# A change to a kernel

A Trainium2 kernel in Tile for eight cores. Each change is traced through the code before it is run; then its result is given, and at the end why.

## The inputs

From the reference program:

~~~python
kernel_name = 'mk_seq_postln_d1_jaxref_r8_5f2724'
_drawn_inputs = setup_float32
def setup_float32(seed: int=0):
    np.random.seed(seed)
    _w = jnp.asarray
    def _L0_attn_setup():
        import jax, jax.numpy as jnp
        import numpy as np
        D_MODEL = 128
        N_HEADS = 16
        HEAD_DIM = D_MODEL // N_HEADS
        key = jax.random.key(0)
        ks = jax.random.split(key, 5)
        x = jax.random.normal(ks[0], (2, 256, D_MODEL), dtype=jnp.float32)
        s_in = 1.0 / np.sqrt(D_MODEL)
        qkv_w = jax.random.uniform(ks[1], (3 * D_MODEL, D_MODEL), jnp.float32, -s_in, s_in)
        qkv_b = jax.random.uniform(ks[2], (3 * D_MODEL,), jnp.float32, -s_in, s_in)
        out_w = jax.random.uniform(ks[3], (D_MODEL, D_MODEL), jnp.float32, -s_in, s_in)
        out_b = jax.random.uniform(ks[4], (D_MODEL,), jnp.float32, -s_in, s_in)
        return {'x': x, 'qkv_w': qkv_w, 'qkv_b': qkv_b, 'out_w': out_w, 'out_b': out_b}
    _L0_attn_in = _L0_attn_setup()
    def _L0_ffn_setup():
        import jax, jax.numpy as jnp
        import numpy as np
        E = 8
        TOPK = 2
        def _moe_forward(x, Wg, W1, W2, W3):
            B, S, D = x.shape
            xt = x.reshape(-1, D)
            T = xt.shape[0]
            logits = xt @ Wg.T
            scores = jax.nn.softmax(logits, axis=-1)
            w, idx = jax.lax.top_k(scores, TOPK)
            w = w / (w.sum(axis=-1, keepdims=True) + 1e-20)
            cw = jnp.zeros((T, E), xt.dtype).at[jnp.arange(T)[:, None], idx].add(w)
            h = jax.nn.silu(jnp.einsum('td,ehd->teh', xt, W1)) * jnp.einsum('td,ehd->teh', xt, W3)
            out = jnp.einsum('teh,edh->ted', h, W2)
            y = jnp.einsum('te,ted->td', cw, out)
            return y.reshape(B, S, D)
        key = jax.random.key(0)
        k0, k1, k2, k3, k4 = jax.random.split(key, 5)
        B, S, D, H = (1, 256, 128, 352)
        scale = 0.02
        x = jax.random.normal(k0, (B, S, D), jnp.float32)
        Wg = jax.random.normal(k1, (E, D), jnp.float32) * scale
        W1 = jax.random.normal(k2, (E, H, D), jnp.float32) * scale
        W2 = jax.random.normal(k3, (E, D, H), jnp.float32) * scale
        W3 = jax.random.normal(k4, (E, H, D), jnp.float32) * scale
        return {'x': x, 'Wg': Wg, 'W1': W1, 'W2': W2, 'W3': W3}
    _L0_ffn_in = _L0_ffn_setup()
    _d = {'L0_attn_x': _L0_attn_in['x'], 'L0_attn_qkv_w': _L0_attn_in['qkv_w'], 'L0_attn_qkv_b': _L0_attn_in['qkv_b'], 'L0_attn_out_w': _L0_attn_in['out_w'], 'L0_attn_out_b': _L0_attn_in['out_b'], 'L0_ffn_Wg': _L0_ffn_in['Wg'], 'L0_ffn_W1': _L0_ffn_in['W1'], 'L0_ffn_W2': _L0_ffn_in['W2'], 'L0_ffn_W3': _L0_ffn_in['W3']}
    _x0 = _d['L0_attn_x']
    _d['L0_attn_x'] = jax.random.normal(jax.random.fold_in(jax.random.key(0), 1), (32, 256, 128), dtype=_x0.dtype)
    del _x0
    return _d
def setup_float32(seed=0):
    import zlib
    import numpy as np
    out = dict(_drawn_inputs(seed))
    spreads = {}
    factors = {'L0_ffn_Wg': 8.0, 'L0_ffn_W1': 8.0, 'L0_ffn_W2': 8.0, 'L0_ffn_W3': 8.0}
    for name, (base, spread) in spreads.items():
        noise = np.random.default_rng([zlib.crc32(name.encode()), seed]).standard_normal(out[name].shape)
        drawn = base * np.exp(spread * noise) if base else spread * noise
        out[name] = jnp.asarray(drawn.astype(out[name].dtype))
    for name, factor in factors.items():
        out[name] = (out[name] * factor).astype(out[name].dtype)
    return out
def setup_inputs():
    return {k: jnp.asarray(v).astype(jnp.bfloat16) for k, v in setup_float32(0).items()}
~~~

## The kernel

This version passes the check below.

~~~python
import numpy as np
import ml_dtypes
import concourse.bass as bass
from concourse import mybir
from contextlib import ExitStack
F32 = mybir.dt.float32
BF = mybir.dt.bfloat16
I32 = mybir.dt.int32
U32 = mybir.dt.uint32
ACT = mybir.ActivationFunctionType
ALU = mybir.AluOpType
AX = mybir.AxisListType
ET = mybir.EngineType
NB = 4
S = 256
T = NB * S
D = 128
H = 16
E = 8
HID = 352
NF = E * HID // 128
SCALE = 1.0 / float(np.sqrt(8.0))
SAFE = 60.0
NS = 5
PATHB = (1, 4, 6, 9)
YLAG = 4
EPS = 1e-5
def input_shard_spec():
    return {"L0_attn_x": (("core_a", "core_b", "hbm"), None, None)}
def _consts():
    p = np.arange(128)
    cf = np.zeros((128, 48), np.float32)
    for j in range(4):
        cf[:, j] = (p % 32) // 8 == j
        cf[:, 4 + j] = ((p % 32) // 8 == (j + 1) % 4) & (p % 8 == 0)
    cf[:, 8] = EPS
    cf[:, 16:32] = (p[:, None] // 8 == np.arange(16)[None, :])
    cf[:, 32:40] = np.arange(8)[None, :]
    cf[:, 40:48] = np.arange(8)[None, :]
    cb = np.zeros((128, 256), np.float32)
    cb[:, :128] = np.eye(128)
    cb[:, 128:] = np.eye(128) - 1.0 / 128
    neg = np.where(p[None, :] > p[:, None], np.float32(-3e38), np.float32(0)).astype(np.float32)
    return cf, cb.astype(ml_dtypes.bfloat16), neg
def kernel(tc, ins, outs):
    nc = tc.nc
    with ExitStack() as es:
        _body(tc, nc, es, ins, outs[0])
def _body(tc, nc, es, ins, out):
    x = ins["L0_attn_x"][:, :, :].flatten_outer_dims()
    cf_np, cb_np, neg_np = _consts()
    cf_d = nc.inline_tensor(cf_np, name="cf_d")
    cb_d = nc.inline_tensor(cb_np, name="cb_d")
    neg_d = nc.inline_tensor(neg_np, name="neg_d")
    sb = es.enter_context(tc.tile_pool(name="sb", bufs=1))
    wk = es.enter_context(tc.tile_pool(name="wk", bufs=2))
    psm = es.enter_context(tc.tile_pool(name="psm", bufs=1, space=bass.MemoryType.PSUM))
    psa_cm = tc.tile_pool(name="psa", bufs=2, space=bass.MemoryType.PSUM)
    psa = psa_cm.__enter__()
    def big():
        return psa.tile([128, 2, 512], F32, name="big", tag="big", bufs=2)
    turn = [0, 0, True]
    def slot(tag, i, shape, dt):
        turn[i] += 1
        if turn[2] and turn[i] % 2 == 0:
            return psa.tile(shape, dt, name=tag + "b", tag=tag + "b", bufs=1)
        return psm.tile(shape, dt, name=tag, tag=tag, bufs=1)
    def misc(shape, dt=F32):
        return slot("misc", 0, shape, dt)
    def acc(shape):
        return slot("acc", 1, shape, F32)
    kept = {}
    def pt(name, b, shape, dt):
        if (name, b) not in kept:
            kept[name, b] = sb.tile(shape, dt, name="%s%d" % (name, b))
        return kept[name, b]
    xT = sb.tile([128, T], BF, name="xT")
    qkvn = sb.tile([128, 3, 128], BF, name="qkvn")
    cb = sb.tile([128, 256], BF, name="cb")
    cf = sb.tile([128, 48], F32, name="cf")
    bqkv = sb.tile([128, 3], BF, name="bqkv")
    wo = sb.tile([128, 128], BF, name="wo")
    wg = sb.tile([8, 128], BF, name="wg")
    bo = sb.tile([128, 1], BF, name="bo")
    w1t = sb.tile([128, E * HID], BF, name="w1t")
    w3t = sb.tile([128, E * HID], BF, name="w3t")
    w2n = sb.tile([128, E, HID], BF, name="w2n")
    w2t = sb.tile([128, NF, 128], BF, name="w2t")
    neg = sb.tile([128, 128], F32, name="neg")
    nc.sync.dma_start_transpose(xT[:, None, :], x)
    nc.scalar.dma_start(out=cb[:], in_=cb_d[:, :])
    nc.scalar.dma_start(out=qkvn[:], in_=ins["L0_attn_qkv_w"][:, :].rearrange("(c p) d -> p c d", p=128))
    nc.gpsimd.dma_start(out=cf[:], in_=cf_d[:, :])
    nc.gpsimd.dma_start(out=bqkv[:], in_=ins["L0_attn_qkv_b"][:].rearrange("(c p) -> p c", p=128))
    nc.sync.dma_start(out=wo[:], in_=ins["L0_attn_out_w"][:, :])
    nc.sync.dma_start(out=wg[:], in_=ins["L0_ffn_Wg"][:, :])
    nc.sync.dma_start(out=bo[:], in_=ins["L0_attn_out_b"][:].rearrange("(p c) -> p c", c=1))
    nc.sync.dma_start_transpose(w1t[:, None, :], ins["L0_ffn_W1"][:, :, :].flatten_outer_dims())
    nc.sync.dma_start_transpose(w3t[:, None, :], ins["L0_ffn_W3"][:, :, :].flatten_outer_dims())
    nc.sync.dma_start(out=w2n[:], in_=ins["L0_ffn_W2"][:, :, :].rearrange("e d h -> d e h"))
    nc.sync.dma_start(out=neg[:], in_=neg_d[:, :])
    nc.sync.dma_start_transpose(w2t[:], w2n[:].rearrange("d e h -> d (e h)"))
    ident = cb[:, 0:128]
    QK = sb.tile([128, NB, 2, S], BF, name="QK")
    Qp = sb.tile([128, 4, T], BF, name="Qp")
    SQ = sb.tile([128, NB, 2, S], BF, name="SQ")
    CG = sb.tile([128, 144], BF, name="CG")
    WO2 = sb.tile([128, 144], BF, name="WO2")
    brow = sb.tile([1, 144], BF, name="brow")
    flag = sb.tile([1, 1], I32, name="flag")
    qkvT = sb.tile([128, 3, 128], BF, name="qkvT")
    warm = sb.tile([1, 8], F32, name="warm")
    dummy = sb.tile([128, 512], BF, name="dummy")
    ones1 = sb.tile([1, 128], BF, name="ones1")
    VV = sb.tile([128, 4 * NB, 8, 18], BF, name="VV")
    mask = sb.tile([128, 64], BF, name="mask")
    nmask = sb.tile([128, 64], BF, name="nmask")
    hsum = sb.tile([128, 32], BF, name="hsum")
    identf = sb.tile([128, 128], F32, name="identf")
    mhalf = sb.tile([128, 2, 1], F32, name="mhalf")
    def setup():
        nc.vector.memset(warm[:], 0.0)
        nc.scalar.activation(warm[:], warm[:], ACT.Exp)
        nc.vector.memset(dummy[:], 0.0)
        nc.vector.memset(ones1[:], 1.0)
        nc.vector.memset(mhalf[:], -0.5)
        nc.gpsimd.memset(mask[:], 3e38)
        nc.gpsimd.memset(nmask[:], 0.0)
        for hf in (slice(0, 64), slice(64, 128)):
            nc.gpsimd.affine_select(out=nmask[hf, :], in_=nmask[hf, :], pattern=[[1, 64]], base=0, channel_multiplier=-1, compare_op=ALU.is_ge, fill=-3e38)
            nc.gpsimd.affine_select(out=mask[hf, :], in_=mask[hf, :], pattern=[[1, 64]], base=0, channel_multiplier=-1, compare_op=ALU.is_ge, fill=0.0)
        nc.vector.memset(VV[:, 0:4], 0.0)
        nc.vector.memset(VV[0:64, 0:4, :, 8:9], 1.0)
        nc.vector.memset(VV[64:128, 0:4, :, 17:18], 1.0)
        nc.gpsimd.memset(VV[:, 4:16], 0.0)
        nc.gpsimd.memset(VV[0:64, 4:16, :, 8:9], 1.0)
        nc.gpsimd.memset(VV[64:128, 4:16, :, 17:18], 1.0)
        wps = big()
        for i in range(7):
            nc.tensor.matmul(wps[:, 0, :], lhsT=dummy[:, 0:128], rhs=dummy[:], start=True, stop=True)
    def setup2():
        nc.gpsimd.memset(hsum[:], 0.0)
        nc.gpsimd.tensor_copy(out=hsum[:, 0:16], in_=cf[:, 16:32])
        nc.gpsimd.tensor_copy(out=identf[:], in_=ident)
    def prep_w():
        pw = misc([128, 3, 128], BF)
        for c in range(3):
            nc.tensor.transpose(pw[:, c, :], qkvn[:, c, :], ident)
        nc.vector.tensor_copy(out=qkvT[:], in_=pw[:])
    held = {}
    def qk_pe(b):
        for w in range(2):
            pq = held["qk", b, w] = misc([128, S])
            nc.tensor.matmul(pq[:], lhsT=qkvT[:, w, :], rhs=xT[:, b * S:b * S + S], start=True, stop=True)
    def qk_cp(b, w, act=False):
        pq = held.pop(("qk", b, w))
        if act:
            nc.scalar.activation(QK[:, b, w, :], pq[:], ACT.Identity, bias=bqkv[:, w:w + 1])
        else:
            nc.vector.tensor_scalar(out=QK[:, b, w, :], in0=pq[:], scalar1=bqkv[:, w:w + 1], scalar2=None, op0=ALU.add)
    def pad(b, js, eng):
        cs = slice(b * S, b * S + S)
        for j in js:
            eng.tensor_scalar(out=Qp[:, j, cs], in0=QK[:, b, 0, :], scalar1=cf[:, j:j + 1], scalar2=None, op0=ALU.mult)
    def prep_v(b):
        pv = misc([128, 4, 64])
        w0 = qkvT[:, 2, :].rearrange("c (p a d) -> c a p d", a=2, d=8)
        w2 = qkvT[:, 2, :].rearrange("c (g a m) -> c a g m", g=2, a=2)
        for k in range(4):
            c0 = b * S + 64 * k
            for a in range(2):
                nc.tensor.matmul(pv[64 * a:64 * a + 64, k, :], lhsT=xT[:, c0:c0 + 64], rhs=w2[:, a] if k == 2 else w0[:, a], start=True, stop=True)
        for a in range(2):
            nc.vector.tensor_copy(out=VV[64 * a:64 * a + 64, 4 * b:4 * b + 4, :, 9 * a:9 * a + 8],
                                  in_=pv[64 * a:64 * a + 64, :, :].rearrange("p k (h d) -> p k h d", d=8))
    wgT = sb.tile([128, 8], BF, name="wgT")
    def small_w():
        nc.vector.tensor_copy(out=CG[:, 0:128], in_=cb[:, 128:256])
        pw = misc([128, 8], BF)
        nc.tensor.transpose(pw[:], wg[:], cb[0:8, 0:8])
        nc.vector.tensor_copy(out=wgT[:], in_=pw[:])
    def small_w1():
        pg = misc([128, 8])
        nc.tensor.matmul(pg[:], lhsT=cb[:, 128:256], rhs=wgT[:], start=True, stop=True)
        nc.vector.tensor_copy(out=CG[:, 128:136], in_=pg[:])
        nc.vector.tensor_tensor(out=CG[:, 136:144], in0=pg[:], in1=CG[:, 128:136], op=ALU.subtract)
    def small_w2():
        pwo = misc([128, 144])
        nc.tensor.matmul(pwo[:], lhsT=wo[:], rhs=CG[:], start=True, stop=True)
        g2 = sb.tile([128, 144], F32, name="g2")
        nc.vector.tensor_copy(out=g2[:], in_=pwo[:])
        nc.vector.tensor_copy(out=WO2[:, 0:128], in_=g2[:, 0:128])
        nc.vector.tensor_tensor(out=g2[:, 128:136], in0=g2[:, 128:136], in1=g2[:, 136:144], op=ALU.add)
        nc.vector.tensor_copy(out=WO2[:, 128:136], in_=g2[:, 128:136])
        nc.vector.tensor_tensor(out=WO2[:, 136:144], in0=g2[:, 128:136], in1=WO2[:, 128:136], op=ALU.subtract)
    def small_w3():
        pb = misc([1, 144])
        nc.tensor.matmul(pb[:], lhsT=bo[:], rhs=CG[:], start=True, stop=False)
        nc.tensor.matmul(pb[:], lhsT=bqkv[:, 2:3], rhs=WO2[:], start=False, stop=True)
        nc.vector.tensor_copy(out=brow[:], in_=pb[:])
    def bound1(b, eng):
        eng.tensor_tensor(out=SQ[:, b], in0=QK[:, b], in1=QK[:, b], op=ALU.mult)
    nmax = sb.tile([128, 1], F32, name="nmax")
    bmax = sb.tile([1, 1], F32, name="bmax")
    def bound2():
        pn = misc([128, 512])
        for b in range(NB):
            nc.tensor.matmul(pn[32 * b:32 * b + 32, :], lhsT=hsum[:], rhs=SQ[:, b].rearrange("p w q -> p (w q)"), start=True, stop=True)
        nc.vector.tensor_reduce(out=nmax[:], in_=pn[:], axis=AX.X, op=ALU.max)
    def bound3():
        pbd = misc([1, 128])
        nc.tensor.matmul(pbd[:], lhsT=nmax[:], rhs=identf[:], start=True, stop=True)
        nc.vector.tensor_reduce(out=bmax[:], in_=pbd[:], axis=AX.X, op=ALU.max)
        nc.vector.tensor_scalar(out=flag[:], in0=bmax[:], scalar1=SAFE / SCALE, scalar2=None, op0=ALU.is_le)
    def g_s(k, Kp=None):
        b, r = k // NS, k % NS
        jj, gg = r // 2, r % 2
        Sp = big()
        def mm(o, g, j, kt, start):
            rg = slice(32 * g, 32 * g + 32)
            k0 = b * S + 64 * kt
            lhsT = QK[rg, b, 1, 64 * kt:64 * kt + 64] if Kp is None else Kp[rg, j, k0:k0 + 64]
            nc.tensor.matmul(o, lhsT=lhsT, rhs=Qp[rg, j, k0:(b + 1) * S], start=start, stop=True, skip_group_check=True)
        if r == 4:
            for j in range(4):
                for g in (0, 1, 2, 3):
                    mm(Sp[64 * (g % 2):64 * (g % 2) + 64, g // 2, 128 * j:128 * j + 128], g, j, 2, True)
        else:
            for pi in range(2):
                v = Sp[:, pi, :].rearrange("p (u q) -> p u q", u=2)[:, :, 0:64]
                nc.tensor.matmul(v, lhsT=ident, rhs=nmask[:, None, :].to_broadcast([128, 2, 64]), start=True, stop=False, skip_group_check=True)
                nc.tensor.matmul(Sp[:, pi, 448:512], lhsT=ident, rhs=nmask[:], start=False, stop=False, skip_group_check=True)
            for kt, c0 in ((0, 0), (1, 256), (3, 448)):
                for a in range(2):
                    for pi in range(2):
                        mm(Sp[64 * a:64 * a + 64, pi, c0:c0 + S - 64 * kt], 2 * gg + pi, 2 * jj + a, kt, False)
        return Sp
    Ps, Os = {}, {}
    def g_exp(k, Sp):
        P = Ps[k] = wk.tile([128, 2, 512], BF, name="P", tag="P", bufs=4)
        nc.scalar.activation(P[:].rearrange("p i q -> p (i q)"), Sp[:].rearrange("p i q -> p (i q)"), ACT.Exp, scale=SCALE)
    def g_mask(k):
        P = Ps[k]
        if k % NS == 4:
            v = P[:].rearrange("p i (j q) -> p (i j) q", j=4)[:, :, 0:64]
            nc.vector.tensor_tensor(out=v, in0=v, in1=mask[:, None, :].to_broadcast([128, 8, 64]), op=ALU.min)
    def g_av(k):
        b, r = k // NS, k % NS
        jj, gg = r // 2, r % 2
        if r == 0:
            Os[b] = acc([128, 2, 8, 18])
        O, P = Os[b], Ps[k]
        def mm(o, l, v, start=False, stop=False):
            nc.tensor.matmul(o, lhsT=l, rhs=v, start=start, stop=stop, skip_group_check=True)
        if r == 4:
            Oh = O[:, 1].rearrange("p h (a v) -> p (h a) v", a=2)
            for be in range(2):
                for j in range(4):
                    h0 = 8 * be + j
                    mm(Oh[:, h0:h0 + 5:4, :], P[:, be, 128 * j:128 * j + 128], VV[:, 4 * b + 2, 4 * be + j, :], stop=(be == 1 and j == 3))
        else:
            for pi in range(2):
                p = 2 * (2 * gg + pi) + jj
                v = [VV[:, 4 * b + kt, p, :] for kt in range(4)]
                mm(O[:, 0, p, :], P[:, pi, 0:128], v[0], start=(r == 0 and pi == 0))
                mm(O[64:128, 0, p, :], P[:, pi, 256:320], v[1])
                mm(O[:, 1, p, :], P[:, pi, 128:256], v[0])
                mm(O[:, 1, p, :], P[:, pi, 320:448], v[1])
                mm(O[64:128, 1, p, :], P[:, pi, 448:512], v[3])
    onact = set()
    def copy(b, out, in_):
        if b in onact:
            nc.scalar.copy(out=out, in_=in_)
        else:
            nc.vector.tensor_copy(out=out, in_=in_)
    def f_norm(b):
        Ov = Os[b][:].rearrange("p t h (a v) -> p t (h a) v", a=2)
        rec = wk.tile([128, 2, H, 1], F32, name="rec")
        nc.vector.reciprocal(out=rec[:], in_=Ov[:, :, :, 8:9])
        On = pt("On", b, [128, 2, 128], BF)
        nc.vector.tensor_tensor(out=On[:].rearrange("p t (h d) -> p t h d", d=8), in0=Ov[:, :, :, 0:8],
                                in1=rec[:].to_broadcast([128, 2, H, 8]), op=ALU.mult)
    def f_ot(b):
        ps = held["ot", b] = misc([128, 2, 128], BF)
        On = pt("On", b, [128, 2, 128], BF)
        for t in range(2):
            nc.tensor.transpose(ps[:, t, :], On[:, t, :], ident)
    def f_otcp(b):
        copy(b, pt("OT", b, [128, 2, 128], BF)[:], held.pop(("ot", b))[:])
    def f_r(b):
        OT = pt("OT", b, [128, 2, 128], BF)
        R = held["r", b] = misc([128, 2, 144])
        for t in range(2):
            q0 = b * S + t * 128
            nc.tensor.matmul(R[:, t, :], lhsT=OT[:, t, :], rhs=WO2[:], start=True, stop=False)
            nc.tensor.matmul(R[:, t, :], lhsT=xT[:, q0:q0 + 128], rhs=CG[:], start=False, stop=False)
            nc.tensor.matmul(R[:, t, :], lhsT=ones1[:], rhs=brow[:], start=False, stop=True)
    def f_rcp(b):
        copy(b, pt("RS", b, [128, 2, 144], F32)[:], held.pop(("r", b))[:])
    def ln_stats(srcs, mv, rstd):
        st = wk.tile([128, 2, 6], F32, name="st")
        for t in range(2):
            nc.vector.bn_stats(out=st[:, t, :], in_=srcs[t])
        for t in range(2):
            nc.vector.bn_aggr(out=mv[:, t, :], in_=st[:, t, :])
        ve = wk.tile([128, 2, 1], F32, name="ve")
        nc.vector.tensor_scalar(out=ve[:], in0=mv[:, :, 1:2], scalar1=EPS, scalar2=None, op0=ALU.add)
        nc.gpsimd.tensor_tensor(out=rstd[:], in0=ve[:], in1=mhalf[:], op=ALU.pow)
    def f_ln(b):
        RS = pt("RS", b, [128, 2, 144], F32)
        mv, rstd = pt("mv", b, [128, 2, 2], F32), pt("rstd", b, [128, 2, 1], F32)
        ln_stats([RS[:, t, 0:128] for t in range(2)], mv, rstd)
    def f_x1(b):
        RS = pt("RS", b, [128, 2, 144], F32)
        mv, rstd = pt("mv", b, [128, 2, 2], F32), pt("rstd", b, [128, 2, 1], F32)
        x1 = pt("x1", b, [128, 2, 128], BF)
        for t in range(2):
            nc.vector.tensor_scalar(out=x1[:, t, :], in0=RS[:, t, 0:128], scalar1=mv[:, t, 0:1], scalar2=rstd[:, t, :], op0=ALU.subtract, op1=ALU.mult)
    def f_x1t(b):
        px = held["x1t", b] = misc([128, 2, 128], BF)
        for t in range(2):
            nc.tensor.transpose(px[:, t, :], pt("x1", b, [128, 2, 128], BF)[:, t, :], ident)
    def f_x1tcp(b):
        copy(b, pt("x1T", b, [128, 256], BF)[:], held.pop(("x1t", b))[:].rearrange("p t q -> p (t q)"))
    def f_gate(b):
        RS, rstd = pt("RS", b, [128, 2, 144], F32), pt("rstd", b, [128, 2, 1], F32)
        L = pt("L", b, [128, 2, 8], F32)
        nc.vector.tensor_tensor(out=L[:], in0=RS[:, :, 128:136], in1=RS[:, :, 136:144], op=ALU.add)
        m8 = wk.tile([128, 2, 8], F32, name="m8")
        for t in range(2):
            nc.vector.max(out=m8[:, t, :], in_=L[:, t, :])
        top = pt("top", b, [128, 2, 8], F32)
        rest = wk.tile([128, 2, 8], F32, name="rest")
        mk = pt("mk", b, [128, 2, 8], F32)
        nc.vector.memset(top[:], 3e38)
        nc.vector.tensor_copy(out=top[:, :, 0:2], in_=m8[:, :, 0:2])
        for t in range(2):
            nc.vector.match_replace(out=rest[:, t, :], in_to_replace=top[:, t, :], in_values=L[:, t, :], imm_value=-3e38)
        nc.vector.tensor_tensor(out=mk[:], in0=rest[:], in1=L[:], op=ALU.not_equal)
        nc.vector.tensor_tensor(out=L[:], in0=L[:], in1=m8[:, :, 0:1].to_broadcast([128, 2, 8]), op=ALU.subtract)
        nc.vector.tensor_tensor(out=L[:], in0=L[:], in1=rstd[:].to_broadcast([128, 2, 8]), op=ALU.mult)
    def f_ex(b):
        ex = pt("ex", b, [128, 2, 8], F32)
        nc.scalar.activation(ex[:], pt("L", b, [128, 2, 8], F32)[:], ACT.Exp if b < 2 else ACT.Tanh, scale=1.0 if b < 2 else 0.5)
    def f_cw(b):
        mk, ex = pt("mk", b, [128, 2, 8], F32), pt("ex", b, [128, 2, 8], F32)
        if b >= 2:
            den = wk.tile([128, 2, 8], F32, name="den")
            nc.vector.tensor_scalar(out=den[:], in0=ex[:], scalar1=-1.0, scalar2=1.0, op0=ALU.mult, op1=ALU.add)
            nc.vector.reciprocal(out=den[:], in_=den[:])
            nc.vector.scalar_tensor_tensor(out=ex[:], in0=ex[:], scalar=1.0, in1=den[:], op0=ALU.add, op1=ALU.mult)
        sm = wk.tile([128, 2, 1], F32, name="sm")
        s2 = wk.tile([128, 2, 1], F32, name="s2")
        exm = wk.tile([128, 2, 8], F32, name="exm")
        nc.vector.tensor_tensor(out=exm[:], in0=ex[:], in1=mk[:], op=ALU.mult)
        nc.vector.tensor_reduce(out=sm[:], in_=ex[:], axis=AX.X, op=ALU.add)
        nc.vector.tensor_reduce(out=s2[:], in_=exm[:], axis=AX.X, op=ALU.add)
        nc.vector.scalar_tensor_tensor(out=s2[:], in0=sm[:], scalar=1e-20, in1=s2[:], op0=ALU.mult, op1=ALU.add)
        nc.vector.reciprocal(out=s2[:], in_=s2[:])
        nc.vector.tensor_tensor(out=pt("cw", b, [128, 2, 8], BF)[:], in0=exm[:], in1=s2[:].to_broadcast([128, 2, 8]), op=ALU.mult)
    cwds = [nc.dram_tensor("cwd%d" % b, [16, 128], BF) for b in range(NB)]
    def f_cwt(b):
        pc = misc([16, 128], BF)
        nc.tensor.transpose(pc[:], pt("cw", b, [128, 2, 8], BF)[:].rearrange("p t e -> p (t e)"), ident)
        cwT = pt("cwT", b, [16, 128], BF)
        nc.vector.tensor_copy(out=cwT[:], in_=pc[:])
        nc.sync.dma_start(out=cwds[b][:, :], in_=cwT[:])
        CW = pt("CW", b, [128, 2, 8, 128], BF)
        nc.sync.dma_start(out=CW[:], in_=cwds[b][:, :].rearrange("(o t e) q -> o t e q", o=1, t=2).to_broadcast([128, 2, 8, 128]))
    def f_xe(b, e0, ne, eng):
        xe, CW, x1T = pt("xe", b, [128, 2, 8, 128], BF), pt("CW", b, [128, 2, 8, 128], BF), pt("x1T", b, [128, 256], BF)
        for t in range(2):
            eng.tensor_tensor(out=xe[:, t, e0:e0 + ne], in0=CW[:, t, e0:e0 + ne], in1=x1T[:, None, 128 * t:128 * t + 128].to_broadcast([128, ne, 128]), op=ALU.mult)
    hTs, Ys = {}, {}
    def m_h(n, hh):
        b, u = n // 11, n % 11
        x1T, xe = kept["x1T", b], kept["xe", b]
        HH = hh.tile([128, 2, 512], F32, name="HH", tag="HH", bufs=3)
        for s in range(2):
            f0 = (2 * u + s) * 128
            nc.tensor.matmul(HH[:, 0, s * 256:s * 256 + 256], lhsT=w1t[:, f0:f0 + 128], rhs=x1T[:], start=True, stop=True)
        for s in range(2):
            f0 = (2 * u + s) * 128
            for lo, w in _pieces(f0):
                e = (f0 + lo) // HID
                nc.tensor.matmul(HH[lo:lo + w, 1, s * 256:s * 256 + 256], lhsT=w3t[:, f0 + lo:f0 + lo + w], rhs=xe[:, :, e, :], start=True, stop=True)
        sl = wk.tile([128, 512], BF, name="sl", tag="sl", bufs=4)
        nc.scalar.activation(sl[:], HH[:, 0, :], ACT.Silu)
        hT = hTs[n] = wk.tile([128, 2, 256], BF, name="hT", tag="hT", bufs=10)
        h = hT[:].rearrange("p s q -> p (s q)")
        if u in PATHB and n < 11 * NB - 2:
            h3 = wk.tile([128, 512], BF, name="h3", tag="h3", bufs=3)
            nc.scalar.copy(out=h3[:], in_=HH[:, 1, :])
            nc.gpsimd.tensor_tensor(out=h, in0=h3[:], in1=sl[:], op=ALU.mult)
        else:
            nc.vector.tensor_tensor(out=h, in0=HH[:, 1, :], in1=sl[:], op=ALU.mult)
    def m_y(n):
        b, u = n // 11, n % 11
        if u == 0:
            Ys[b] = acc([128, 2, 128])
            for t in range(2):
                nc.tensor.matmul(Ys[b][:, t, :], lhsT=kept["x1T", b][:, t::2], rhs=ident, start=(t == 0), stop=False, skip_group_check=True)
        for s in range(2):
            k = 2 * u + s
            for t in range(2):
                nc.tensor.matmul(Ys[b][:, t, :], lhsT=hTs[n][:, s, t::2], rhs=w2t[:, k, :], start=False, stop=(k == NF - 1 and t == 1), skip_group_check=True)
    everys = [sb.tile([128, 8, 256], BF, name="every%d" % b) for b in range(NB)]
    def fin(b):
        Y = Ys[b]
        mv, rstd = pt("mv2", b, [128, 2, 2], F32), pt("rstd2", b, [128, 2, 1], F32)
        ln_stats([Y[:, t, :] for t in range(2)], mv, rstd)
    def fin2(b, cc):
        Y = Ys[b]
        mv, rstd = pt("mv2", b, [128, 2, 2], F32), pt("rstd2", b, [128, 2, 1], F32)
        y = wk.tile([128, 2, 128], BF, name="y", tag="y", bufs=4)
        for t in range(2):
            nc.vector.tensor_scalar(out=y[:, t, :], in0=Y[:, t, :], scalar1=mv[:, t, 0:1], scalar2=rstd[:, t, :], op0=ALU.subtract, op1=ALU.mult)
        cc.remote_dma_broadcast_einops(everys[b][:], y[:].rearrange("p t d -> p (t d)"), remote_sem=cc.sems[b], repeat="R p f -> S p R f")
        cc.wait_inc(cc.sems[b], 16, acquire=[everys[b][:]])
    def store(b):
        nc.sync.dma_start(out=out[:, :, :].rearrange("(r b) (p t) d -> b p r (t d)", b=NB, t=2)[b], in_=everys[b][:])
    tasks = {}
    replay = []
    NG = NS * NB
    MS = NG + 2
    def due(step, f, *a, redo=False):
        tasks.setdefault(step, []).append((f, a))
        if redo:
            replay.append((f, a))
    due(0, setup2)
    due(0, prep_v, 0)
    due(0, qk_pe, 1)
    due(1, qk_cp, 1, 0)
    due(1, qk_cp, 1, 1)
    due(1, pad, 1, range(4), nc.gpsimd)
    due(1, bound1, 0, nc.gpsimd)
    due(2, small_w)
    due(3, small_w1)
    due(3, prep_v, 1)
    due(4, qk_pe, 2)
    due(4, qk_cp, 2, 0)
    due(4, pad, 2, range(4), nc.gpsimd)
    due(5, qk_cp, 2, 1)
    due(5, small_w2)
    due(5, bound1, 1, nc.gpsimd)
    due(6, small_w3)
    due(7, f_norm, 0)
    due(7, prep_v, 2)
    due(8, f_ot, 0, redo=True)
    due(8, f_otcp, 0, redo=True)
    due(8, bound1, 2, nc.gpsimd)
    due(9, f_r, 0, redo=True)
    due(9, f_rcp, 0, redo=True)
    due(9, f_ln, 0, redo=True)
    due(9, qk_pe, 3)
    due(9, qk_cp, 3, 0)
    due(9, qk_cp, 3, 1)
    due(9, pad, 3, range(4), nc.gpsimd)
    due(10, f_x1, 0, redo=True)
    due(10, f_gate, 0, redo=True)
    due(11, f_ex, 0, redo=True)
    due(11, f_x1t, 0, redo=True)
    due(11, f_x1tcp, 0, redo=True)
    due(12, f_norm, 1)
    due(12, f_cw, 0, redo=True)
    due(13, f_cwt, 0, redo=True)
    due(13, bound1, 3, nc.gpsimd)
    due(14, prep_v, 3)
    due(15, f_ot, 1, redo=True)
    due(15, f_otcp, 1, redo=True)
    due(16, bound2)
    due(17, f_norm, 2)
    due(17, f_r, 1, redo=True)
    due(17, f_rcp, 1, redo=True)
    due(17, f_ln, 1, redo=True)
    due(18, bound3)
    due(19, f_x1, 1, redo=True)
    due(19, f_gate, 1, redo=True)
    due(20, f_ex, 1, redo=True)
    due(20, f_x1t, 1, redo=True)
    due(20, f_x1tcp, 1, redo=True)
    due(21, f_xe, 0, 0, 4, nc.vector, redo=True)
    due(21, f_xe, 0, 4, 4, nc.vector, redo=True)
    due(22, f_norm, 3)
    m0 = MS + 1
    due(m0, f_cw, 1)
    due(m0 + 1, f_cwt, 1)
    for e in range(8):
        due(m0 + 6 + e // 2, f_xe, 1, e, 1, nc.vector if e % 4 == 3 else nc.gpsimd)
    for b in range(2, NB):
        s0 = m0 + 9 * (b - 2)
        due(s0, f_ot, b)
        due(s0 + 1, f_otcp, b)
        due(s0 + 2, f_r, b)
        due(s0 + 3, f_rcp, b)
        due(s0 + 4, f_ln, b)
        due(s0 + 6, f_x1, b)
        due(s0 + 6, f_gate, b)
        due(s0 + 7, f_ex, b)
        due(s0 + 7, f_x1t, b)
        due(s0 + 8, f_x1tcp, b)
        due(s0 + 9, f_cw, b)
        due(s0 + 10, f_cwt, b)
        for e in range(8):
            due(s0 + 15 + e // 2, f_xe, b, e, 1, nc.vector if e % 2 else nc.gpsimd)
    def run(step):
        for f, a in tasks.pop(step, []):
            f(*a)
    with tc.manual_schedule(engines={ET.PE, ET.Activation, ET.Pool, ET.DVE, ET.SP}):
        setup()
        prep_w()
        qk_pe(0)
        qk_cp(0, 1, act=True)
        qk_cp(0, 0)
        pad(0, (0, 1, 2, 3), nc.vector)
        for k in range(NG + 2):
            if k < NG:
                g_exp(k, g_s(k))
            if 1 <= k <= NG:
                g_mask(k - 1)
            if k >= 2:
                g_av(k - 2)
            run(k)
        run(MS)
        rv = nc.values_load(flag[:], engines=[ET.PE, ET.DVE, ET.Pool, ET.Activation, ET.SP], min_val=0, max_val=1,
                            skip_runtime_bounds_check_because="the flag is the result of a comparison, 0 or 1")
        with tc.If(rv < 1):
            with tc.tile_pool(name="tm", bufs=2) as tm:
                Kp = tm.tile([128, 4, T], BF, name="Kp", bufs=1)
                for j in range(4):
                    for b in range(NB):
                        nc.vector.tensor_scalar(out=Kp[:, j, b * S:b * S + S], in0=QK[:, b, 1, :], scalar1=cf[:, j:j + 1], scalar2=cf[:, 4 + j:5 + j], op0=ALU.mult, op1=ALU.add)
                _true_max(nc, tm, big, misc, Qp, Kp, neg, ident)
                for k in range(NG):
                    g_exp(k, g_s(k, Kp))
                    g_mask(k)
                    g_av(k)
                    if k % NS == NS - 1:
                        f_norm(k // NS)
                for f, a in replay:
                    f(*a)
        psa_cm.__exit__(None, None, None)
        turn[2] = False
        onact.update((1, 2, 3))
        hh = es.enter_context(tc.tile_pool(name="psh", bufs=3, space=bass.MemoryType.PSUM, reuse_waits="tile"))
        ydone, hold = 0, 0
        nsteps = 11 * NB
        with tc.collective(replica_groups=[list(range(8))], shared_outs=[e[:] for e in everys], sems=NB) as cc:
            n = 0
            while ydone < nsteps or tasks:
                if n < nsteps:
                    m_h(n, hh)
                for i in range(2):
                    if n < hold:
                        break
                    if ydone < nsteps and (ydone <= n - YLAG or n >= nsteps):
                        m_y(ydone)
                        ydone += 1
                        if ydone % 11 == 0:
                            b = ydone // 11 - 1
                            fin(b)
                            if b == NB - 1:
                                fin2(b, cc)
                                store(b)
                            else:
                                due(m0 + n + 2, fin2, b, cc)
                                due(m0 + n + 8, store, b)
                            hold = n + 3
                run(m0 + n)
                n += 1
    assert not tasks
def _pieces(f0):
    cut = -f0 % HID
    if cut == 0 or cut >= 128:
        return [(0, 128)]
    if cut == 32:
        return [(0, 32), (32, 32), (64, 64)]
    if cut == 64:
        return [(0, 64), (64, 64)]
    return [(0, 64), (64, 32), (96, 32)]
def _true_max(nc, tm, big, misc, Qp, Kp, neg, ident):
    for b in range(NB):
        for t in range(2):
            q0 = b * S + t * 128
            n = 128 * (t + 1)
            mp = tm.tile([128, 4, 128], BF, name="mp")
            nc.vector.memset(mp[:], 0.0)
            for j in range(4):
                for gg in range(2):
                    Sp = big()
                    for i in range(2):
                        rg = slice(32 * (gg * 2 + i), 32 * (gg * 2 + i) + 32)
                        nc.tensor.matmul(Sp[:, i, 0:n], lhsT=Qp[rg, j, q0:q0 + 128], rhs=Kp[rg, j, b * S:b * S + n], start=True, stop=True)
                    ms = tm.tile([128, 2, 256], F32, name="ms")
                    if t:
                        nc.vector.tensor_copy(out=ms[:, :, 0:128], in_=Sp[:, :, 0:128])
                    nc.vector.tensor_tensor(out=ms[:, :, n - 128:n], in0=Sp[:, :, n - 128:n], in1=neg[:, None, :].to_broadcast([128, 2, 128]), op=ALU.add)
                    mx = tm.tile([128, 2, 1], F32, name="mx")
                    nc.vector.tensor_reduce(out=mx[:], in_=ms[:, :, 0:n], axis=AX.X, op=ALU.max)
                    for i in range(2):
                        r = 32 * (gg * 2 + i) + 8 * ((j + 1) % 4)
                        nc.vector.tensor_scalar(out=mp[:, j, r:r + 1], in0=mx[:, i, :], scalar1=-1.0, scalar2=None, op0=ALU.mult)
            for j in range(4):
                pm = misc([128, 128])
                nc.tensor.matmul(pm[:], lhsT=mp[:, j, :], rhs=ident, start=True, stop=True)
                nc.vector.tensor_tensor(out=Qp[:, j, q0:q0 + 128], in0=pm[:], in1=Qp[:, j, q0:q0 + 128], op=ALU.add)
~~~

## The check

Each version is built for the chip and then run in the instruction-level simulator with its race detector on. The run must end, and the outputs must be finite and agree with the reference within bounds. A version can fail by a data race, a semaphore race, a deadlock, NaN or inf, wrong values, a read of memory that it has not written, or a refusal by the build. The simulator fills memory that was never written with NaN and refuses most reads of bytes that still belong to an earlier tile. Tile gives a tile its slot at its first write; tiles of one tag take their slots in the order in which the code first writes them, while other ready work may be reordered; a deadlock over slots is found when the kernel is built.

## Change 1, to the kernel above

~~~diff
--- before.py
+++ after.py
@@ -135,9 +135,11 @@
         nc.gpsimd.memset(VV[:, 4:16], 0.0)
         nc.gpsimd.memset(VV[0:64, 4:16, :, 8:9], 1.0)
         nc.gpsimd.memset(VV[64:128, 4:16, :, 17:18], 1.0)
-        wps = big()
-        for i in range(7):
-            nc.tensor.matmul(wps[:, 0, :], lhsT=dummy[:, 0:128], rhs=dummy[:], start=True, stop=True)
+        fill(8)
+    def fill(n):
+        wps = misc([128, 512])
+        for i in range(n):
+            nc.tensor.matmul(wps[:], lhsT=dummy[:, 0:128], rhs=dummy[:], start=True, stop=True)
     def setup2():
         nc.gpsimd.memset(hsum[:], 0.0)
         nc.gpsimd.tensor_copy(out=hsum[:, 0:16], in_=cf[:, 16:32])
@@ -259,14 +261,14 @@
                     h0 = 8 * be + j
                     mm(Oh[:, h0:h0 + 5:4, :], P[:, be, 128 * j:128 * j + 128], VV[:, 4 * b + 2, 4 * be + j, :], stop=(be == 1 and j == 3))
         else:
+            full, half = [], []
             for pi in range(2):
                 p = 2 * (2 * gg + pi) + jj
                 v = [VV[:, 4 * b + kt, p, :] for kt in range(4)]
-                mm(O[:, 0, p, :], P[:, pi, 0:128], v[0], start=(r == 0 and pi == 0))
-                mm(O[64:128, 0, p, :], P[:, pi, 256:320], v[1])
-                mm(O[:, 1, p, :], P[:, pi, 128:256], v[0])
-                mm(O[:, 1, p, :], P[:, pi, 320:448], v[1])
-                mm(O[64:128, 1, p, :], P[:, pi, 448:512], v[3])
+                full += [(O[:, 0, p, :], P[:, pi, 0:128], v[0]), (O[:, 1, p, :], P[:, pi, 128:256], v[0]), (O[:, 1, p, :], P[:, pi, 320:448], v[1])]
+                half += [(O[64:128, 0, p, :], P[:, pi, 256:320], v[1]), (O[64:128, 1, p, :], P[:, pi, 448:512], v[3])]
+            for i, m in enumerate(full + half if r == 0 else half + full):
+                mm(*m, start=(r == 0 and i == 0))
     onact = set()
     def copy(b, out, in_):
         if b in onact:
@@ -432,14 +434,17 @@
     due(0, qk_pe, 1)
     due(1, qk_cp, 1, 0)
     due(1, qk_cp, 1, 1)
-    due(1, pad, 1, range(4), nc.gpsimd)
+    due(1, pad, 1, (0, 1), nc.vector)
     due(1, bound1, 0, nc.gpsimd)
     due(2, small_w)
+    due(1, pad, 1, (2, 3), nc.gpsimd)
+    due(4, pad, 2, (2, 3), nc.gpsimd)
+    due(9, pad, 3, (2, 3), nc.gpsimd)
     due(3, small_w1)
     due(3, prep_v, 1)
     due(4, qk_pe, 2)
     due(4, qk_cp, 2, 0)
-    due(4, pad, 2, range(4), nc.gpsimd)
+    due(4, pad, 2, (0, 1), nc.vector)
     due(5, qk_cp, 2, 1)
     due(5, small_w2)
     due(5, bound1, 1, nc.gpsimd)
@@ -455,7 +460,7 @@
     due(9, qk_pe, 3)
     due(9, qk_cp, 3, 0)
     due(9, qk_cp, 3, 1)
-    due(9, pad, 3, range(4), nc.gpsimd)
+    due(9, pad, 3, (0, 1), nc.vector)
     due(10, f_x1, 0, redo=True)
     due(10, f_gate, 0, redo=True)
     due(11, f_ex, 0, redo=True)
@@ -509,10 +514,12 @@
     with tc.manual_schedule(engines={ET.PE, ET.Activation, ET.Pool, ET.DVE, ET.SP}):
         setup()
         prep_w()
+        fill(2)
         qk_pe(0)
         qk_cp(0, 1, act=True)
         qk_cp(0, 0)
         pad(0, (0, 1, 2, 3), nc.vector)
+        fill(4)
         for k in range(NG + 2):
             if k < NG:
                 g_exp(k, g_s(k))
~~~

### Trace

1. The hunks, in order.
 - `setup`: the `big()` warm-up tile and its seven matmuls become `fill(8)`. New `fill(n)` takes a `misc([128, 512])` tile in PSUM (tags `misc`/`miscb`) and reads `dummy`.
 - `g_av`: same operands, new order. Lists `full` and `half` are issued full-first at r == 0 and half-first otherwise; start is only on i == 0 at r == 0. Touches the `acc`/`accb` banks, `P` and `VV`.
 - Task list: `pad` for b = 1, 2, 3 is split into js (0, 1) on `nc.vector` and js (2, 3) on `nc.gpsimd`. Three gpsimd lines are placed after `due(2, small_w)`. Touches `QK` and `Qp`.
 - Main: `fill(2)` after `prep_w()` and `fill(4)` after `pad(0, ...)`.

2. `fill` in `setup`. Does the name exist when called? `def fill(n)` stands in `_body` and is bound before `setup()` is called, so yes. `dummy` is written by `nc.vector.memset(dummy[:], 0.0)` earlier in `setup`. The output is [128, 512] fp32, which is 2048 bytes, exactly one bank, legal for one matmul. Each matmul has start=True, so nothing accumulates on stale bits.
 The banks: `misc`, `acc`, `miscb` and `accb` take one each and `big` takes 2 x 2, giving 8. `misc` already had 2 KiB slots by bank padding (and `bound2` uses [128, 512]), so there is no growth.

3. Slot turns. `turn[0]` now runs: fill(8) 1 -> `misc`; `prep_w` 2 -> `miscb`; fill(2) 3 -> `misc`; `qk_pe(0)` 4 -> `miscb` and 5 -> `misc`; fill(4) 6 -> `miscb`; `prep_v(0)` 7 -> `misc`; `qk_pe(1)` 8 -> `miscb` and 9 -> `misc`. Can a slot wait on a later instruction in the same queue? Both `qk_cp(0, ...)` calls are issued before fill(4), and both `qk_cp(1, ...)` run first at step 1, before `small_w` takes turn 10. At step 4 `qk_pe(2)` holds two tiles; w = 0 is copied at step 4 and w = 1 at the head of step 5, before `small_w2` needs a slot. While `turn[2]` is True, two consecutive turns differ in tag, so the parity shift creates no cycle. A fill tile has no reader, so its release rests on its matmuls alone.

4. `g_av`, first trip b = 0, r = 0: jj = 0, gg = 0, and pi 0, 1 give p = 0, 2. Six full entries go first. Entry i = 0 is `O[:, 0, 0, :]` over 128 partitions with start=True, which clears the whole bank's bits in all four quadrants. The rest have start=False: `O[:, 1, 0, :]` first overwrites where its bits are clear, then the `P[:, pi, 320:448]` matmul adds. Then the four half entries add onto partitions 64 to 127.
 Was 320:448 an accumulation onto the same columns before? Yes, the operands are unchanged.

5. `g_av`, middle trip r = 2: jj = 1, gg = 0, p = 1, 3. The half entries come first: `O[64:128, 0, 1, :]` finds clear bits in quadrants 2 and 3 and overwrites, setting bits there only. Then `O[:, 0, 1, :]` overwrites partitions 0 to 63 and adds on 64 to 127. The Trainium skill's PSUM page gives the bit per 32-partition quadrant and fp32 column, and 64:128 is exactly two quadrants, so the mixed case sums correctly. Last trip r = 4 is untouched and adds onto columns already started. The later `f_norm` reads after all of them through the tile's dependencies. Calling `mm(*m, start=...)` binds o, l, v as declared. The reorder gives the same sums.

6. Task order. `due` does `tasks.setdefault(step, []).append((f, a))`, and `run` does `for f, a in tasks.pop(step, [])`, so a step runs in the order in which its lines were registered. What does each step's list hold?
 Step 1: `qk_cp 1,0`, `qk_cp 1,1`, `pad 1 (0,1)` on vector, `bound1 0`, then `pad 1 (2,3)` on gpsimd. `QK[:, 1, 0, :]` is written before both pads. This step is sound.

7. Step 4. The registering lines in text order are `due(4, pad, 2, (2, 3), nc.gpsimd)` (printed above `due(3, small_w1)`), then `due(4, qk_pe, 2)`, `due(4, qk_cp, 2, 0)`, `due(4, pad, 2, (0, 1), nc.vector)`. So the gpsimd pad runs first. It reads `in0=QK[:, b, 0, :]` with b = 2.
 Who wrote `QK[:, 2, 0, :]` before that? `QK` is one tile from pool `sb`, with no memset. `qk_cp(0, ...)` writes b = 0 and step 1 writes b = 1. The only writer of b = 2, w = 0 is `qk_cp(2, 0)`, two entries later in the same list. Could the dependency tracker turn it round? It works from traced order, so the pair is recorded as a read followed by a write, and the later copy waits for the pad. The pad therefore reads bytes that nothing has written, on every schedule.

8. Step 9 repeats it. `pad 3 (2,3)` is the first entry, ahead of `f_r 0`, `qk_pe 3` and `qk_cp 3, 0`, so `QK[:, 3, 0, :]` is read unwritten too.

9. Consequence of step 7. Those reads give NaN in the simulator, and `Qp[:, 2:4, 512:768]` takes it. No later pad rewrites j = 2, 3 for b = 2. `g_s` for k = 12 to 14 would multiply it: jj = 1 at r = 2, 3 uses j = 2 + a, and r = 4 uses all j. NaN would then pass through the exponent into `O`. It is not a race, because the read-then-write order is held by a dependency, and not a deadlock, because the pad waits on no later instruction.

10. Remaining places. The vector pads for js (0, 1) follow their `qk_cp` in each list and write `Qp` columns disjoint from the gpsimd half. Their operands are SBUF bf16 with an fp32 per-partition scalar from `cf`, legal on the Vector engine. fill(2) and fill(4) only add matmuls before existing ones on the tensor queue.

11. Weighing. The fills, slots and `g_av` reorder close. The certain fault is the misplaced gpsimd pad at step 4, met before the one at step 9: it reads never-written `QK` bytes on every schedule, with NaN downstream as its symptom. The forecast is a failure by an unwritten read; a report as NaN is the nearest alternative.

Verdict before the run: it reads memory that it has not written, or goes out of bounds (chance of passing: 3 in 100).

### Result

The version read memory that it had not written, or went out of bounds.

~~~text
concourse.bass_interp.WorkerFailure: Worker process crashed during simulation: 1 (exit code 1), 2 (exit code 1), 3 (exit code 1), 4 (exit code 1), 5 (exit code 1), 6 (exit code 1), 7 (exit code 1), 8 (exit code 1)
Worker 1 raised RuntimeError: Attempt to read data for sbuf tensor QK_132 (id: 19) accessed memory that's uninitialized
(The other workers' errors are in this exception's `raised`, and on stderr.)
~~~

## Trying a fix

Step 7 of the trace found it: `due(4, pad, 2, (2, 3), nc.gpsimd)` is registered before `due(4, qk_cp, 2, 0)`, so it reads `QK[:, 2, 0, :]`, likely the uninitialized part of `QK_132` that all eight workers meet. Step 8 names the same slip at step 9, mended here too.

~~~diff
--- before.py
+++ after.py
@@ -439,6 +439,4 @@
     due(2, small_w)
     due(1, pad, 1, (2, 3), nc.gpsimd)
-    due(4, pad, 2, (2, 3), nc.gpsimd)
-    due(9, pad, 3, (2, 3), nc.gpsimd)
     due(3, small_w1)
     due(3, prep_v, 1)
@@ -446,4 +444,5 @@
     due(4, qk_cp, 2, 0)
     due(4, pad, 2, (0, 1), nc.vector)
+    due(4, pad, 2, (2, 3), nc.gpsimd)
     due(5, qk_cp, 2, 1)
     due(5, small_w2)
@@ -462,4 +461,5 @@
     due(9, qk_cp, 3, 1)
     due(9, pad, 3, (0, 1), nc.vector)
+    due(9, pad, 3, (2, 3), nc.gpsimd)
     due(10, f_x1, 0, redo=True)
     due(10, f_gate, 0, redo=True)
~~~

Both gpsimd pads now follow the `qk_cp` that writes their `QK` input, and all four `Qp` columns are written before `g_s` reads them at k = 10 and k = 15. No tile, slot turn or byte is added. The remaining risk is a second fault hidden behind the first, in the fill tiles' slots or the reordered `g_av` sums. Both were recounted as sound, so a pass is likely. Chance of passing: 93 in 100.

The patched version passed the check.

The pass confirms that both moved pads, at steps 4 and 9, together cure the fault, in the simulator only, as the patched version was not run on a chip. Neither move was tested alone. The split, the fills and the `g_av` reorder all stay. "that all eight workers meet" goes too far: eight exits are printed, but only Worker 1's error. The message names only the tile; that the bytes were those of b = 2 is inferred from the code.

## Why change 1 failed

The deciding rule comes from the code: `run` keeps the order of the `due` lines, and that is program order, from which dependencies are drawn. Before the change each gpsimd `pad` line stood below the `qk_cp` that fills its input. On a chip (not run) the misplaced pad would take leftover SBUF bytes into `Qp`, no later pad would rewrite j = 2, 3 of that batch, and nothing would make its scores right.

The trace in hindsight. The forecast before the first run was right, by the right cause, and step 7 decided it. Recounted: the turns of step 3 (fill(8) 1, fill(2) 3, fill(4) 6, `small_w` 10), step 9's columns 512:768 and k = 12 to 14, and the list orders of steps 4 and 9 agree with the code. Step 9's NaN was not shown: the simulator stopped at the read itself. The second fault, of step 8, was never reported by a run; the patched version mends it along with the first. That version keeps the fills and the `g_av` reorder, so its pass settles those doubts in the simulator only.

To carry over. When a task is split or re-registered in a list that runs in registration order, write out each step's list and check that every reader's entry stands after the entry, in that list or in an earlier one, that writes the values it needs.
